# A change to a kernel

A Trainium2 kernel in raw Bass. Each change is traced through the code before it is run; then its result is given, and at the end why.

## The inputs

The reference program's inputs, by name, type and shape:

~~~text
x: float32 [6250, 128]
src: int32 [206250]
dst: int32 [206250]
edge_attr_2: float32 [206250, 2]
edge_type_50: int32 [206250]
L0_gnn_W: float32 [128, 256]
L0_gnn_b: float32 [128]
L1_gnn_W_src: float32 [128, 128]
L1_gnn_att_src: float32 [1, 4, 32]
L1_gnn_att_dst: float32 [1, 4, 32]
L1_gnn_W_res: float32 [128, 128]
L1_gnn_bias: float32 [128]
L1_gnn_gamma: float32 [128]
L1_gnn_beta: float32 [128]
L2_gnn_bases: float32 [4, 128, 128]
L2_gnn_comps: float32 [50, 4]
L2_gnn_alpha: float32 [50, 1]
L3_gnn_W1: float32 [258, 128]
L3_gnn_b1: float32 [128]
L3_gnn_gamma: float32 [128]
L3_gnn_beta: float32 [128]
L3_gnn_W2: float32 [128, 128]
L3_gnn_b2: float32 [128]
~~~

## The kernel

This version passes the check below. Parts that the changes do not touch are left out, as marked.

~~~python
from contextlib import ExitStack
import concourse.bass as bass
from concourse import mybir
ALU = mybir.AluOpType
ACT = mybir.ActivationFunctionType
AX_X = mybir.AxisListType.X
F32 = mybir.dt.float32
I32 = mybir.dt.int32
U16 = mybir.dt.uint16
BF16 = mybir.dt.bfloat16
ds = bass.ds
P = 128
TILE_SHIFT = 7
PAIR_SHIFT = 8
FEAT = 128
HEADS = 4
CH = FEAT // HEADS
PAIR = 2
GROUP = 4
# ... lines 20 to 23 left out
ABSENT = 1e30
SMALL = 1e-20
def gnn_program(nc, x, src, dst, edge_attr, edge_type, L0_W, L0_b, L1_W_src, L1_att_src, L1_att_dst,
# ... lines 27 to 31 left out
    BUCKETS = TILES + 1
# ... lines 33 to 42 left out
    MAPC = -(-PAIRS // P)
    GROUPS = CHUNKS // GROUP
    NAT_GROUPS = COLS // GROUP
    assert COLS % GROUP == 0 and FULL == P - 1
    RELS, BASES = L2_comps.shape
    DREC = 2
# ... lines 49 to 52 left out
    XROW = FEAT + 1 + DREC
    DUMPS = RING * GROUP * P
    ROW = FEAT + HEADS
    SCORES = 3 * HEADS
# ... lines 57 to 67 left out
    with ExitStack() as ctx:
        def sb(name, shape, dt=F32):
            return ctx.enter_context(nc.sbuf_tensor(name, shape, dt))[:]
        sem_names = []
        def sem(name):
            sem_names.append(name)
            return ctx.enter_context(nc.semaphore(name))
        NAT = (5 + KEYS + NREC) * COLS
        LAYERS = BUCKETS * FEAT * (1 + BASES)
        FILL_CHUNKS = 60
        region = sb("region", [P, max(NAT + FILL_CHUNKS * XROW, LAYERS)])
# ... lines 79 to 85 left out
        X = region[:, 0:at].rearrange("p (t f) -> p t f", f=FEAT)
# ... lines 87 to 93 left out
        rel_late = region[:, BUCKETS * FEAT:late]
        rel_ahead = region[:, late:LAYERS]
        comps_t = region[:, LAYERS:LAYERS + BASES * RELS].rearrange("p (b r) -> p b r", b=BASES)
        rows8 = region[:, at:at + WAVE * GROUP * ROW].rearrange("p (r u k) -> p r u k", r=WAVE, u=GROUP)[:, :, :, 0:XROW]
        kind_at = at + WAVE * GROUP * ROW
        kind_hot = region[:, kind_at:kind_at + GROUP * RELS].rearrange("p (u r) -> p u r", u=GROUP)
        kind_at += GROUP * RELS
        kind_coef = region[:, kind_at:kind_at + GROUP * BASES * RELS].rearrange("p (u b r) -> p u b r", u=GROUP, b=BASES)
        squares = region[:, at:at + TILES * FEAT].rearrange("p (t f) -> p t f", f=FEAT)
        Pt_flat = region[:, at:at + BUCKETS * FEAT]
        Pt = Pt_flat.rearrange("p (t f) -> p t f", f=FEAT)
        at += BUCKETS * FEAT
# ... lines 106 to 111 stand in the diff
        wide = sb("wide", [P, RING, GROUP, P])
        sq = sb("sq", [P, 2, GROUP, P])
        stD = sb("staged_dst", [P, RING, GROUP, DREC])
        stS = sb("staged_src", [P, RING, GROUP, SREC])
        stN = sb("staged_nat", [P, RING, GROUP, NREC])
# ... lines 117 to 119 left out
        coefs = sb("coefs", [P, 2, GROUP, BASES])
# ... lines 121 to 128 left out
        mapD = sb("map_dst", [1, P * MAPC], U16)
        mapS = sb("map_src", [1, P * MAPC], U16)
        iota16 = sb("iota16", [P, P], BF16)
        ident16 = sb("ident16", [P, P], BF16)
        iota = sb("iota", [P, P])
        diff = sb("diff", [P, P])
        ident = sb("ident", [P, P])
# ... lines 136 to 143 left out
        comps = sb("comps", [P, RELS, BASES])
        alpha = sb("alpha", [P, RELS])
# ... lines 146 to 148 left out
        col = sb("col", [P, BUCKETS])
        col2 = sb("col2", [P, BUCKETS])
        root = sb("root", [P, P])
        att = sb("att", [P, BUCKETS, SCORES])
        selfw = sb("selfw", [P, BUCKETS, HEADS])
# ... lines 154 to 160 stand in the diff
        attcol = sb("attcol", [P, 2])
        W0 = sb("W0", [P, 2, FEAT])
        W_src = sb("W_src", [P, FEAT + SCORES])
        W_res = sb("W_res", [P, FEAT])
        bases = sb("bases", [P, BASES, FEAT])
# ... lines 166 to 182 left out
        banks = [ctx.enter_context(nc.psum_tensor(f"bank{i}", [P, 512], F32))[:] for i in range(8)]
        padS = hot.rearrange("p q u n -> p (q u n)")
# ... lines 185 to 191 left out
        WAVE_ROUNDS = [-(-(GROUPS - r) // WAVE) for r in range(WAVE)]
        hot16 = hot.rearrange("p q u n -> p (q u n)").bitcast(BF16)[:, 0:RING * GROUP * P].rearrange(
            "p (q u n) -> p q u n", q=RING, u=GROUP)
        key_hot = hotT.rearrange("p q u n -> p (q u n)").bitcast(BF16)[:, 0:RING * KEYS * GROUP * BUCKETS].rearrange(
            "p (q k u t) -> p q k u t", q=RING, k=KEYS, u=GROUP)
# ... lines 197 to 202 stand in the diff
        def pair_out(q, j, width):
            return banks[q % 2][:, j * ROW:j * ROW + width]
        s_const = sem("const_ready")
        s_setup = sem("setup_steps")
        s_keys = sem("keys_loaded")
# ... lines 208 to 242 left out
        presets = []
        class Pass:
# ... lines 245 to 265 left out
            def gathered(self, i):
                return i * (16 * GROUP) + (16 * GROUP + self.gathered0)
        s_node = {what: sem(f"nodes_{what}") for what in ("start", "fetched", "turned", "copied", "product", "taken")}
# ... lines 269 to 275 left out
        def when(i, q, more=0):
            return 4 * i + (q + more)
# ... lines 278 to 282 left out
        def pipeline(eng, stages, groups=GROUPS, ring=RING):
            stages = [(*stage, groups)[:3] for stage in stages]
            ahead = max(lead for _, lead, _ in stages)
            last = (groups - ahead) // ring
            def step(i, q, within=groups):
                for f, lead, n in stages:
                    g = q + lead
                    if not isinstance(i, int):
                        if n >= within:
                            f(i + g // ring if g >= ring else i, g % ring)
                    elif 0 <= ring * i + g < n:
                        f((ring * i + g) // ring, g % ring)
            def loop(i0, i1, within):
                with eng.Fori(i0, i1) as i:
                    for q in range(ring):
                        step(i, q, within)
            for s in range(-ahead, ring):
                step(s // ring, s % ring)
            short = min(n for _, _, n in stages)
            if short < groups:
                until = min((n - lead) // ring for _, lead, n in stages if n == short)
                loop(1, until, short)
                for q in range(ring):
                    step(until, q)
                loop(until + 1, last, groups)
            else:
                loop(1, last, groups)
            for s in range(last * ring, groups):
                step(s // ring, s % ring)
        s_staged = [sem(f"records_staged{q}") for q in range(RING)]
        s_gathered = [sem(f"rows_gathered{q}") for q in range(RING)]
        p0 = Pass("l0", "hot turned hotT summed", None, gathers=False)
        p0b = Pass("l0b", "hot summed", p0, loads=0, gathers=False)
        p1a = Pass("l1a", "hot turned hotT spread weighted", p0b)
        p1b = Pass("l1b", "hot turned hotT spread used weighted scaled summed", p1a, loads=1, gathers=False)
        p2 = Pass("l2", "hot scaled used", p1b)
        p3a = Pass("l3a", "hot turned hotT summed", p2)
        p3b = Pass("l3b", "hot weighted summed", p3a, gathers=False)
        s_payload = sem("l0_payload_copied")
        s_rows = sem("l0_rows_ready")
        s_rscat = [sem(f"l0_rows_scattered{q}") for q in range(RING)]
        s_degsum = sem("l0_degrees_summed")
        s_degadd = sem("l0_degrees_added")
# ... lines 326 to 331 stand in the diff
        s_recT = sem("l3a_records_turned")
        s_recTc = sem("l3a_records_copied")
        s_square = sem("l3a_squares")
        s_sqsum = sem("l3a_squares_summed")
# ... lines 336 to 340 left out
        s_col_out = sem("l3b_scale_turned")
        for s in s_hstored + s_rows_stored:
            presets.append((s, 16))
        for ps in (p0b, p1b, p3a, p3b):
# ... lines 345 to 350 stand in the diff
                    (p1a.weighted, 2 * PAIRS_OF_GROUP), (s_max, PAIRS_OF_GROUP * RING),
                    (p1b.spread, 2), (p1b.used, 2), (s_exp, 2), (s_last_base, RING),
                    (p2.used, 2 * GROUP), (p2.scaled, GROUP * RING), (s_square, RING), (s_sqsum, 2)]
        n0 = NodeLoop(None, sources=2)
        n1a = NodeLoop(n0)
        n1b = NodeLoop(n1a)
        n2 = NodeLoop(n1b, sources=BASES, turn=False)
# ... lines 358 to 361 left out
        presets += [(s, 16) for s in s_cstored]
# ... lines 363 to 373 left out
        def _(sp):
            def load_by_partition(flat, width, to, done):
                body = flat[0:FULL * COLS * width].rearrange("(p n) -> p n", p=FULL)
                most = FULL // 16 * 16
                sp.dma_start(to[0:most], body[0:most]).then_inc(done, 16)
                sp.dma_start(to[most:FULL], body[most:FULL]).then_inc(done, 16)
                sp.dma_start(to[FULL:FULL + 1, 0:REST * width],
                             flat[FULL * COLS * width:].rearrange("(p n) -> p n", p=1)).then_inc(done, 16)
# ... lines 382 to 415 left out
            sp.dma_start(xp_table[PAD_NODE:NODES, FEAT:ROW], zeros[:, 0:HEADS]).then_inc(s_table0, 16)
            sp.wait_ge(s_fill, 16 * S_FILLS)
            sp.wait_ge(s_fields, 4)
            def stage_nat(i, q):
# ... lines 420 to 423 left out
                sp.dma_start(stN[:, q], natS[:, ds(16 * i + 4 * q, 4), :]).then_inc(s_nstage[q], 16)
# ... lines 425 to 431 left out
            def stage_records(ps, st, view, also=None):
                def stage(i, q):
                    if not (isinstance(i, int) and i == 0):
# ... lines 435 to 438 left out
                        else:
                            sp.wait_ge(ps.hot, when(i, q, -3))
                        if ps is p1a:
                            sp.wait_ge(s_rows_stored[q], 16 * i + 16)
                        elif ps is p2:
                            sp.wait_ge(s_gathered[q], i * (16 * GROUP) + ps.gathered0)
                    sp.dma_start(st[:, q], view[:, ds(16 * i + 4 * q, 4), :]).then_inc(s_staged[q], 16)
                pipeline(sp, [(stage, 0)] + ([(also, 0)] if also is not None else []))
            def load_rows(i, q):
                sp.wait_ge(p1b.summed, when(i, q, 1))
                sp.dma_start(G[:, q], xp_edges[:, ds(16 * i + 4 * q, 4), :]).then_inc(s_rows_loaded[q], 16)
# ... lines 450 to 452 left out
            def load_x_rows(i, r):
                if not (isinstance(i, int) and i == 0):
                    sp.wait_ge(p0b.summed, wave(i, r, RING + 1 - WAVE))
                sp.dma_start(rows8[:, r], rows_view[:, ds(32 * i + 4 * r, 4), :]).then_inc(s_wave[r], 16)
# ... lines 457 to 460 left out
            sp.dma_start(table[:, :, FEAT:ROW], att[:, 0:TILES, 2 * HEADS:SCORES]).then_inc(s_stored, 16)
# ... lines 462 to 466 left out
            for q in range(RING):
                sp.wait_ge(s_gathered[q], p1a.gathered1)
# ... lines 469 to 491 left out
            def load_hidden(i, r):
# ... lines 493 to 497 left out
                if not (isinstance(i, int) and i == 0):
                    sp.wait_ge(p3b.summed, wave(i, r, RING + 1 - WAVE))
                sp.dma_start(hid(r), hidden[:, ds(32 * i + 4 * r, 4), :]).then_inc(s_wave[r], 16)
# ... lines 501 to 506 left out
        def _(pool):
# ... lines 508 to 529 left out
            def scatter_rows(i, q):
                pool.wait_ge(s_payload, when(i, q, 1))
                pool.wait_ge(s_rows, when(i, q, 3))
# ... lines 533 to 539 left out
            def gather_rows(ps, st, table, width):
                def gather(i, q):
                    if ps is p1a:
                        pool.wait_ge(s_rows_stored[q], 16 * i + 16)
                        if not (isinstance(i, int) and i == 0):
                            pool.wait_ge(p1a.spread, 8 * i + (2 * q - 6))
# ... lines 546 to 549 left out
                    for u in range(GROUP):
                        pool.indirect_dma_start(out=G[:, q, u, 0:width], out_offset=None, in_=table,
                                                in_offset=offset(st[:, q, u, 0:1].bitcast(I32))
                                                ).then_inc(s_gathered[q], 16)
# ... lines 554 to 561 left out
            def gather_q(i, r):
# ... lines 563 to 567 left out
                for u in range(GROUP):
                    pool.indirect_dma_start(out=G[:, q, u, 0:FEAT], out_offset=None, in_=q_table,
                                            in_offset=offset(stM[:, h, q, u, 0:1].bitcast(I32))
                                            ).then_inc(s_gathered[q], 16)
            pipeline(pool, [(gather_q, 0)], ring=WAVE)
        @block.scalar
        def _(act):
# ... lines 575 to 582 left out
            for t in range(BUCKETS + 1):
                if t >= 2:
                    act.wait_ge(s_sign, t - 1)
                act.activation(sign_junk[:, t % 2], key_tiles[:, 1], ACT.Sign,
                               scale=2.0, bias=half_step[:, t:t + 1], accum_out=signs[:, t:t + 1]
                               ).then_inc(s_sign, 1)
            act.activation(natS[:, :, 0].bitcast(I32), key_d, ACT.Copy).then_inc(s_fields, 1)
            act.activation(natS[:, :, MOVED].bitcast(I32), key_s, ACT.Copy).then_inc(s_fields, 1)
            act.wait_ge(s_kinds, 96)
            act.activation(natS[:, :, KIND], kind, ACT.Copy).then_inc(s_fields, 1)
            act.activation(natS[:, :, ATTR:ATTR + 2], attr_in, ACT.Copy).then_inc(s_fields, 1)
# ... lines 594 to 607 left out
            act.dma_start(mapD, mapD_dram.rearrange("(a c) -> a c", a=1)).then_inc(s_maps, 16)
            act.dma_start(mapS, mapS_dram.rearrange("(a c) -> a c", a=1)).then_inc(s_maps, 16)
            act.wait_ge(s_w_tr, 1)
            act.activation(W0.rearrange("p k f -> p (k f)"), banks[0][:, 0:2 * FEAT], ACT.Copy).then_inc(s_w_copied, 1)
            act.activation(W_src[:, 0:FEAT], banks[0][:, 2 * FEAT:3 * FEAT], ACT.Copy).then_inc(s_w_copied, 1)
            act.activation(W_res, banks[0][:, 3 * FEAT:4 * FEAT], ACT.Copy).then_inc(s_w_copied, 1)
            act.wait_ge(s_w_tr, 2)
            act.activation(W_src[:, FEAT:FEAT + SCORES], banks[1][:, 0:SCORES], ACT.Copy).then_inc(s_w_copied, 1)
            def feed(nl, sources, turn=True):
                n = len(sources)
                def fetch(t2, r):
                    act.wait_ge(nl.turned if turn else nl.product, t2 * 2 + (r + 1 + (nl.turned0 if turn else nl.done0)))
                    for k, a in enumerate(sources):
                        act.activation(xs[:, r, k:k + 1, :], a[:, ds(t2 * 2 + r, 1), 0:FEAT], ACT.Copy
                                       ).then_inc(nl.fetched, 1)
                def bring_back(t2, r):
                    act.wait_ge(nl.turned, t2 * 2 + (r + 3 + nl.turned0))
                    act.wait_ge(nl.product, t2 * 2 + (r + 1 + nl.done0))
                    act.activation(xT[:, r, 0:n, :], banks[r][:, 0:n * P].rearrange("p (k f) -> p k f", k=n),
# ... lines 627 to 645 stand in the diff
                act.wait_ge(s_degsum, when(i, q, 1))
                act.activation(hotT[:, q % 2].rearrange("p u n -> p (u n)"), turned16[q % 2], ACT.Copy
                               ).then_inc(p0.hotT, 1)
            def take_rows(i, q):
                act.wait_ge(p0.summed, when(i, q, 3))
                if not (isinstance(i, int) and i == 0):
                    act.wait_ge(s_rscat[q], 64 * i)
                act.activation(G[:, q, :, 0:FEAT], banks[q % 2].rearrange("p (u f) -> p u f", u=GROUP), ACT.Copy
                               ).then_inc(s_rows, 1)
            def store_coefs(i, q):
                act.wait_ge(s_coef, 12 * i + (3 * q + 3))
                act.dma_start(recS_dram.rearrange("(p c) k -> p c k", p=P)[:, ds(16 * i + 4 * q, 4), SREC - BASES:SREC],
                              coefs[:, q % 2]).then_inc(s_cstored[q % 2], 16)
            pipeline(act, [(turn_back, 1), (take_rows, 0), (store_coefs, 0)])
            feed(n0, [X, acc])
# ... lines 661 to 676 stand in the diff
            take_root(BUCKETS)
            def scale_hot(i, q):
                act.wait_ge(p2.hot, when(i, q, 1))
                for u in range(GROUP):
                    act.wait_ge(p2.used, 16 * i + (4 * q + u + 5))
                    for b in range(BASES - 1):
                        ins = act.activation(wide[:, u, b, :], hot[:, q, u, :], ACT.Copy,
                                             scale=stS[:, q, u, 4 + b:5 + b])
                    ins.then_inc(p2.scaled, 1)
            pipeline(act, [(scale_hot, 0)])
            feed(n2, [rel_acc[:, :, b * P:(b + 1) * P] for b in range(BASES)], turn=False)
            take_root(TILES)
            feed(n3a, [X])
            def copy_hotT_records(i, r):
                act.wait_ge(p3a.turned, wave(i, r, 5))
                act.wait_ge(p3a.summed, wave(i, r, 3))
                act.activation(hotT[:, r % 2].rearrange("p u n -> p (u n)"), banks[4 + r % 2], ACT.Copy
                               ).then_inc(p3a.hotT, 1)
                if r % RING == 0:
                    h = r // RING
                    act.wait_ge(s_recT, 2 * i + (h + 1))
                    act.wait_ge(p3a.summed, wave(i, r, RING - WAVE + RING))
                    act.activation(recT[:, h], banks[6 + h][:, 0:P], ACT.Copy).then_inc(s_recTc, 1)
            def square(i, r):
                act.wait_ge(s_sqsum, wave(i, r, 1))
                act.wait_ge(p3a.added, 16 * i + (2 * r + 10))
                act.activation(sq[:, r % 2], wide[:, r % RING], ACT.Square).then_inc(s_square, 1)
                act.dma_start(hidden[:, ds(32 * i + 4 * r, 4), :], wide[:, r % RING]).then_inc(s_hstored[r % RING], 16)
# ... lines 705 to 709 left out
        def _(pe):
            def load_tiles(row, i, q):
                _, v = nc.values_load_multi_w_load_instructions(
                    row[0:1, ds(8 * i + 2 * q, 2)], engines=[mybir.EngineType.PE], min_val=0,
                    max_val=BUCKETS - 1, skip_runtime_bounds_check_because="the maps hold tiles")
                return v
# ... lines 716 to 722 left out
            def raise_totals(i, q):
                pe.wait_ge(s_key_hot, when(i, q, 1))
# ... lines 725 to 742 left out
            for k in range(4):
                ins = pe.transpose(banks[0][:, k * P:(k + 1) * P], raw[:, k, :], ident)
            ins.then_inc(s_w_tr, 1)
# ... lines 746 to 749 left out
            def scatter_hot(ps, width, ready=None):
                def f(i, q):
                    pe.wait_ge(ps.hot, when(i, q, 1))
                    pe.wait_ge(ps.added, 8 * i + (2 * q + 6))
                    if ready is None:
                        pe.wait_ge(s_gathered[q], ps.gathered(i))
                    else:
                        pe.wait_ge(ready, when(i, q, 1))
                    for u in range(GROUP):
                        ins = pe.matmul(pair_out(q, u // PAIR, width), hot[:, q, u, :], G[:, q, u, 0:width],
                                        start=(u % PAIR == 0), stop=(u % PAIR == PAIR - 1))
                    ins.then_inc(ps.summed, 1)
# ... lines 762 to 776 stand in the diff
                for u in range(GROUP):
                    ins = pe.transpose(turned16[q % 2][:, u * P:(u + 1) * P], hot16[:, q, u, :], ident16)
                ins.then_inc(p0.turned, 1)
            def expand_x(i, q):
                pe.wait_ge(p0.hotT, when(i, q, 3))
                pe.wait_ge(s_rows, when(i, q, 1))
                tiles = load_tiles(mapS, i, q)
                for u in range(GROUP):
                    ins = pe.matmul(banks[q % 2][:, u * P:(u + 1) * P], hotT[:, q % 2, u, :],
                                    X[:, ds(tiles[u // PAIR], 1), :], start=True, stop=True)
                ins.then_inc(p0.summed, 1)
            pe.wait_ge(s_x, 32)
            pipeline(pe, [(turn_src, 1), (expand_x, 0)])
            def sum_rows(i, r):
                q = r % RING
                pe.wait_ge(p0b.hot, wave(i, r, 1))
                pe.wait_ge(p0b.added, 16 * i + (2 * r + 6))
                for u in range(GROUP):
                    ins = pe.matmul(pair_out(q, u // PAIR, FEAT + 1), hot[:, q, u, :], rows8[:, r, u, 0:FEAT + 1],
                                    start=(u % PAIR == 0), stop=(u % PAIR == PAIR - 1))
                ins.then_inc(p0b.summed, 1)
            pipeline(pe, [(sum_rows, 0)], ring=WAVE)
            def node_loop(nl, n, product, turn=True):
                def turn_tile(t2, r):
                    pe.wait_ge(nl.fetched, t2 * (2 * n) + (n * r + n + nl.fetched0))
                    pe.wait_ge(nl.copied, t2 * 2 + (r + 1 + nl.turned0))
                    for k in range(n):
                        ins = pe.transpose(banks[r][:, k * P:(k + 1) * P], xs[:, r, k, :], ident)
                    ins.then_inc(nl.turned, 1)
# ... lines 806 to 820 left out
            def spread_scores(i, q):
                pe.wait_ge(s_gathered[q], p1a.gathered(i))
                for j in range(PAIRS_OF_GROUP):
                    pe.wait_ge(p1a.weighted, 8 * i + (2 * q + j + 3))
                    for h in range(HEADS):
                        for c in range(PAIR):
                            at_ = (h % 2) * PAIR_EDGES + c * P
                            score = G[:, q, PAIR * j + c, FEAT + h:FEAT + h + 1]
# ... lines 829 to 845 stand in the diff
                pe.matmul(banks[4][:, 0:FEAT], ones, a[:, 0, 0:FEAT], start=True, stop=False)
                with pe.Fori(1, TILES - 1) as t:
                    pe.matmul(banks[4][:, 0:FEAT], ones, a[:, ds(t, 1), 0:FEAT], start=False, stop=False)
                pe.matmul(banks[4][:, 0:FEAT], ones[0:LAST, :], a[0:LAST, TILES - 1, 0:FEAT],
                          start=False, stop=True).then_inc(s_bn_out, 1)
            def relation_sums(i, q):
                pe.wait_ge(s_gathered[q], p2.gathered(i))
                pe.wait_ge(s_last_base, when(i, q, 5))
                wide_bases = (BASES - 1) * P
                for u in range(GROUP):
                    first, final = u % PAIR == 0, u % PAIR == PAIR - 1
                    to = banks[2 * (q % 2) + u // PAIR]
                    pe.wait_ge(p2.scaled, 16 * i + (4 * q + u + 17))
                    if first:
                        pe.wait_ge(p2.added, 8 * i + (2 * q + u // PAIR + 5))
                    ins = pe.matmul(to[:, 0:wide_bases], G[:, q, u, 0:FEAT],
                                    wide[:, u, 0:BASES - 1].rearrange("p b n -> p (b n)"), start=first, stop=final)
                    if final:
                        for v in range(u - PAIR + 1, u + 1):
                            ins = pe.matmul(to[:, wide_bases:], G[:, q, v, 0:FEAT], sq[:, q % 2, v, :],
                                            start=(v == u - PAIR + 1), stop=(v == u))
                    ins.then_inc(p2.used, 1)
            pipeline(pe, [(relation_sums, 0)])
            def product2(to, r):
                for b in range(BASES):
                    ins = pe.matmul(to[:, 0:FEAT], xs[:, r, b, :], bases[:, b, :],
# ... lines 872 to 889 left out
            def turn_hot16(i, r):
                pe.wait_ge(p3a.hot, wave(i, r, 1))
                pe.wait_ge(p3a.hotT, wave(i, r, 1))
                for u in range(GROUP):
                    ins = pe.transpose(banks[4 + r % 2][:, u * P:(u + 1) * P], hot[:, r % RING, u, :], ident)
                ins.then_inc(p3a.turned, 1)
            def hidden_edges(i, r):
                h, q = r // RING, r % RING
                pe.wait_ge(p3a.hotT, wave(i, r, 3))
                pe.wait_ge(s_recTc, 2 * i + (h + 1))
                pe.wait_ge(p3a.added, 16 * i + (2 * r + 6))
                tiles = load_tiles(mapS, 2 * i + h, q)
                to = banks[r % 2]
                pe.matmul(to, recT[:, h], sel[:, q].rearrange("p u f -> p (u f)"), start=True, stop=False)
                for u in range(GROUP):
                    ins = pe.matmul(to[:, u * P:(u + 1) * P], hotT[:, r % 2, u, :],
                                    Pt[:, ds(tiles[u // PAIR], 1), :], start=False, stop=(u == GROUP - 1))
                ins.then_inc(p3a.summed, 1)
# ... lines 908 to 917 left out
            def scatter_hidden(i, r):
                q = r % RING
                pe.wait_ge(p3b.hot, wave(i, r, 1))
                pe.wait_ge(p3b.added, 16 * i + (2 * r + 6))
                pe.wait_ge(p3b.weighted, wave(i, r, 1))
                for u in range(GROUP):
                    ins = pe.matmul(pair_out(q, u // PAIR, FEAT), hot[:, q, u, :], hid(r)[:, u, :],
                                    start=(u % PAIR == 0), stop=(u % PAIR == PAIR - 1))
                ins.then_inc(p3b.summed, 1)
            pe.wait_ge(s_col_in, 1)
            pe.transpose(banks[4][:, 0:P], scale_row, ident).then_inc(s_col_out, 1)
# ... lines 929 to 931 left out
        def _(dve):
            steps = [0]
            def then(ins):
                steps[0] += 1
                ins.then_inc(s_step, 1)
                dve.wait_ge(s_step, steps[0])
            def load_tiles(row, i, q):
                _, v = nc.values_load_multi_w_load_instructions(
                    row[0:1, ds(8 * i + 2 * q, 2)], engines=[mybir.EngineType.DVE], min_val=0,
                    max_val=BUCKETS - 1, skip_runtime_bounds_check_because="the maps hold tiles")
                return v
# ... lines 943 to 946 left out
            dve.memset(region[:, 2 * COLS:5 * COLS], 0.0).then_inc(s_step, 1)
# ... lines 948 to 971 left out
            with dve.Fori(0, BUCKETS) as t:
                dve.wait_ge(s_cnt, t + 1)
                dve.tensor_scalar(wide.rearrange("p q u n -> p (q u n)")[:, 0:COLS], key_tiles[:, 0], iota[:, ds(t, 1)],
                                  0.0, ALU.is_equal, ALU.add, accum_out=cnt[:, ds(t, 1)]).then_inc(s_cnt, 1)
# ... lines 976 to 1053 left out
            for j in range(SCORES):
                h = j % HEADS
                part = slice(CH * h, CH * (h + 1))
# ... lines 1057 to 1069 left out
            def hot_of(ps, st, free):
                def f(i, q):
                    free(i, q)
                    dve.wait_ge(s_staged[q], ps.staged(i))
                    dve.tensor_tensor((hot16 if ps in (p0, p1a) else hot)[:, q], iota4,
                                      st[:, q, :, 1:2].to_broadcast([P, GROUP, P]), ALU.is_equal
                                      ).then_inc(ps.hot, 1)
                return f
            def free_when_summed(ps):
                return lambda i, q: dve.wait_ge(ps.summed, when(i, q, 1))
            def free_when_turned(ps):
                return lambda i, q: dve.wait_ge(ps.turned, when(i, q, 1))
            def add_sums(ps, row, width):
                def f(i, q):
                    tiles = load_tiles(row, i, q)
                    dve.wait_ge(ps.summed, when(i, q, 5))
                    for j in range(PAIRS_OF_GROUP):
                        dve.wait_ge(ps.added, 8 * i + (2 * q + j + 8))
                        to = acc[:, ds(tiles[j], 1), 0:width]
                        dve.tensor_tensor(to, to, pair_out(q, j, width).unsqueeze(1), ALU.add).then_inc(ps.added, 1)
                return f
# ... lines 1091 to 1096 left out
            def edge_coefs(i, q):
# ... lines 1098 to 1108 left out
                dve.tensor_reduce(coefs[:, q % 2], kind_coef, AX_X, ALU.add).then_inc(s_coef, 1)
            def add_degrees(i, q):
                tiles = load_tiles(mapS, i, q)
                dve.wait_ge(p0.hotT, when(i, q, 3))
                dve.tensor_reduce(deg_part[:, q % 2], hotT[:, q % 2].rearrange("p (j u) n -> p j (u n)", u=PAIR),
                                  AX_X, ALU.add).then_inc(s_degsum, 1)
                dve.wait_ge(s_degsum, when(i, q, 3))
# ... lines 1116 to 1123 left out
            def hot_of_rows(i, r):
                q = r % RING
                dve.wait_ge(p0b.summed, wave(i, r, 1))
                dve.wait_ge(s_wave[r], 16 * i + 16)
                dve.tensor_tensor(hot[:, q], iota4, rows8[:, r, :, XROW - 1:XROW].to_broadcast([P, GROUP, P]), ALU.is_equal
                                  ).then_inc(p0b.hot, 1)
            def add_rows(i, r):
                tiles = load_tiles(mapD, 2 * i + r // RING, r % RING)
                dve.wait_ge(p0b.summed, wave(i, r, 5))
# ... lines 1133 to 1160 left out
                def f(t2, r):
                    dve.wait_ge(nl.product, t2 * 2 + (r + 3 + nl.done0))
                    take(t2 * 2 + r, banks[2 + r])
# ... lines 1164 to 1177 left out
            then(dve.tensor_tensor(Xt, Xt, over_nodes(rows["b0"]), ALU.add))
            layer_norm()
            then(dve.memset(acc_flat, 0.0))
            def take1(t, bank):
                dve.tensor_scalar(acc[:, ds(t, 1), 0:FEAT], bank[:, 0:FEAT].unsqueeze(1), 0.0, None, ALU.add)
# ... lines 1183 to 1188 stand in the diff
                        dve.wait_ge(p1a.hotT, when(i, q, 3))
                    dve.wait_ge(p1a.spread, 8 * i + (2 * q + j + 1))
                    dve.sem_inc(s_seen, 1)
                    for h in range(HEADS):
                        at_ = (h % 2) * PAIR_EDGES
                        ins = dve.tensor_tensor_reduce(
                            out=wide[:, h, 2 * j:2 * j + 2, :], in0=banks[2 * j + h // 2][:, at_:at_ + PAIR_EDGES]
                            .rearrange("p (u n) -> p u n", u=PAIR), in1=hotT[:, q % 2, PAIR * j:PAIR * (j + 1), :],
                            scale=1.0, scalar=-ABSENT, op0=ALU.add, op1=ALU.max,
                            accum_out=chunk_max[:, q % 2, j, h:h + 1])
                    ins.then_inc(p1a.weighted, 1)
                return f
            tiles_now = {}
            def raise_max(j):
                def f(i, q):
                    if j == 0:
                        tiles_now[0] = load_tiles(mapD, i, q)
                    dve.wait_ge(p1a.weighted, 8 * i + (2 * q + j + 5))
                    dve.wait_ge(s_max, 8 * i + (2 * q + j + 8))
                    to = att[:, ds(tiles_now[0][j], 1), HEADS:2 * HEADS]
# ... lines 1209 to 1215 stand in the diff
            then(dve.scalar_tensor_tensor(out=a_max, in0=selfw, scalar=0.2, in1=selfw, op0=ALU.mult, op1=ALU.max))
            then(dve.tensor_tensor(selfw, a_dst, a_src, ALU.add))
            then(dve.scalar_tensor_tensor(out=selfw2, in0=selfw, scalar=0.2, in1=selfw, op0=ALU.mult, op1=ALU.max))
            then(dve.tensor_tensor(selfw, selfw2, a_max, ALU.subtract))
            dve.sem_inc(s_self, 1)
            dve.wait_ge(s_selfexp, 1)
            for h in range(HEADS):
# ... lines 1223 to 1249 stand in the diff
            then(dve.reciprocal(selfw2, selfw))
            for h in range(HEADS):
                then(dve.tensor_tensor(acc[:, 0:TILES, h * CH:(h + 1) * CH], acc[:, 0:TILES, h * CH:(h + 1) * CH],
                                       selfw2[:, 0:TILES, h:h + 1].to_broadcast([P, TILES, CH]), ALU.mult))
            node_loop(n1b, add_to(acc, n1b))
# ... lines 1255 to 1258 left out
            then(dve.tensor_tensor(acc_t, acc_t, over_nodes(mean_row), ALU.subtract))
# ... lines 1260 to 1280 left out
            def add_relations(i, q):
                tiles = load_tiles(mapS, i, q)
# ... lines 1283 to 1287 left out
            def scale_last(i, q):
                dve.wait_ge(p2.hot, when(i, q, 1))
# ... lines 1290 to 1292 left out
            def free_when_scaled(i, q):
                dve.wait_ge(p2.scaled, 16 * i + (4 * q + 4))
                dve.wait_ge(s_last_base, when(i, q, 1))
# ... lines 1296 to 1303 left out
            def take3(t, bank):
                dve.tensor_scalar(Pt[:, ds(t, 1), :], bank[:, 0:FEAT].unsqueeze(1), 0.0, None, ALU.add)
                dve.tensor_scalar(acc[:, ds(t, 1), 0:FEAT], bank[:, FEAT:2 * FEAT].unsqueeze(1), 0.0, None, ALU.add).then_inc(n3a.taken, 1)
# ... lines 1307 to 1323 left out
            def hot_of_round(ps, to, before, free):
                def f(i, r):
                    h, q = r // RING, r % RING
                    free(i, r)
                    if q == 0:
                        dve.wait_ge(s_round[h], 16 * i + (16 + 16 * before[h]))
                    dve.tensor_tensor(to[:, q], iota4, stM[:, h, q, :, 1:2].to_broadcast([P, GROUP, P]), ALU.is_equal
                                      ).then_inc(ps.hot, 1)
                return f
            def make_hidden(i, r):
                q = r % RING
                dve.wait_ge(p3a.summed, wave(i, r, 5))
                dve.wait_ge(s_gathered[q], (32 * GROUP) * i + (16 * GROUP * (r // RING + 1) + p3a.gathered0))
                dve.wait_ge(s_hstored[q], 32 * i + (16 * (r // RING) + 16))
                dve.wait_ge(s_square, wave(i, r, 1))
                dve.tensor_tensor(wide[:, q], banks[r % 2].rearrange("p (u n) -> p u n", u=GROUP),
                                  G[:, q, :, 0:FEAT], ALU.add).then_inc(p3a.added, PAIRS_OF_GROUP)
            pipeline(dve, [(hot_of_round(p3a, hot, (0, 0), lambda i, r: dve.wait_ge(p3a.turned, wave(i, r, 1))), 3),
# ... lines 1342 to 1356 left out
            def floor_hidden(i, r):
                dve.wait_ge(s_wave[r], 16 * i + (16 + 16 * WAVE_ROUNDS[r]))
                dve.tensor_tensor(hid(r), hid(r), over_nodes(floor_row, GROUP), ALU.max
                                  ).then_inc(p3b.weighted, 1)
            def add_hidden(i, r):
                tiles = load_tiles(mapS, 2 * i + r // RING, r % RING)
                dve.wait_ge(p3b.summed, wave(i, r, 5))
# ... lines 1364 to 1367 left out
            pipeline(dve, [(hot_of_round(p3b, hot, ROUNDS_OF, lambda i, r: dve.wait_ge(p3b.summed, wave(i, r, 1))), 3),
# ... lines 1369 to 1409 left out
~~~

## The check

Each version is built for the chip and then run in the instruction-level simulator with its race detector on. The run must end, and the outputs must be finite and agree with the reference within bounds. A version can fail by a data race, a semaphore race, a deadlock, NaN or inf, wrong values, a read of memory that it has not written, or a refusal by the build. The simulator fills memory that was never written with NaN and refuses most reads of bytes that still belong to an earlier tile.

## Change 1, to the kernel above

~~~diff
--- before.py
+++ after.py
@@ -106,6 +106,11 @@
         weighted_pq = region[:, at:at + TILES * FEAT].rearrange("p (t f) -> p t f", f=FEAT)
         at += TILES * FEAT
         weighted_q = region[:, at:at + TILES * FEAT].rearrange("p (t f) -> p t f", f=FEAT)
+        SPLIT = 3
+        PIECES = SPLIT * HEADS
+        att3_at = LAYERS + BASES * RELS
+        att3 = region[:, att3_at:att3_at + BUCKETS * PIECES].bitcast(BF16).rearrange(
+            "p (t s k h) -> p t s k h", s=2, k=SPLIT, h=HEADS)
         G = sb("gathered", [P, RING, GROUP, ROW])
         hot = sb("hot", [P, RING, GROUP, P])
         hotT = sb("hotT", [P, 2, GROUP, P])
@@ -154,7 +159,6 @@
         selfw2 = sb("selfw2", [P, BUCKETS, HEADS])
         chunk_max = sb("chunk_max", [P, 2, GROUP, HEADS])
         e_sum = sb("e_sum", [P, 2, GROUP, HEADS])
-        e_lrelu = sb("e_lrelu", [P, 2, GROUP, HEADS])
         e_arg = sb("e_arg", [P, 2, GROUP, HEADS])
         raw = sb("raw", [P, 4, FEAT])
         blockdiag = sb("blockdiag", [P, SCORES])
@@ -197,6 +201,10 @@
         key_pos = sq.rearrange("p q u n -> p q (u n)")[:, :, 0:KEYS * GROUP * BUCKETS].rearrange(
             "p q (k u t) -> p q k u t", k=KEYS, u=GROUP)
         running = banks[2][:, 0:KEYS * GROUP * BUCKETS].rearrange("p (k u t) -> p k u t", k=KEYS, u=GROUP)
+        plain16 = sq.rearrange("p q u n -> p (q u n)").bitcast(BF16)[:, 0:2 * GROUP * P].rearrange(
+            "p (q u n) -> p q u n", q=2, u=GROUP)
+        cast16 = wide.rearrange("p q u n -> p (q u n)").bitcast(BF16)[:, 0:2 * GROUP * P].rearrange(
+            "p (q u n) -> p q u n", q=2, u=GROUP)
         turned16 = [banks[4 + k].bitcast(BF16)[:, 0:GROUP * P] for k in range(2)]
         def hid(r):
             return wide[:, r] if r < RING else G[:, r - RING, :, 0:FEAT]
@@ -326,6 +334,10 @@
         s_rows_stored = [sem(f"l1a_rows_stored{q}") for q in range(RING)]
         s_rows_loaded = [sem(f"l1b_rows_loaded{q}") for q in range(RING)]
         s_max = sem("l1a_max_taken")
+        s_plain = sem("l1a_plain_turned")
+        s_score = sem("l1a_scores_of_edges")
+        s_edge = sem("l1a_edge_steps")
+        s_cast = sem("l1b_hot_cast")
         s_self = sem("l1_self_arg")
         s_selfexp = sem("l1_self_exp")
         s_exp = sem("l1b_exp")
@@ -345,6 +357,7 @@
             presets.append((ps.summed, RING))
         for ps in (p0, p1a, p3a):
             presets.append((ps.turned, RING))
+        presets += [(p1b.turned, 2), (s_plain, 2), (s_score, 2)]
         for ps in (p0, p1a, p1b, p3a):
             presets.append((ps.hotT, 2))
         presets += [(p0.summed, 2), (s_rows, 2), (s_degsum, 2), (s_key_done, RING), (s_degadd, PAIRS_OF_GROUP),
@@ -627,19 +640,24 @@
                                    ACT.Copy).then_inc(nl.copied, 1)
                 act.wait_ge(nl.start, nl.start0 + 1)
                 pipeline(act, [(fetch, 1)] + ([(bring_back, 0)] if turn else []), groups=TILES, ring=2)
-            def copy_hotT(ps, scale=1.0, bias=0.0):
-                def f(i, q):
-                    act.wait_ge(ps.turned, when(i, q, 1 if ps is p1b else 5))
-                    if ps is p1a:
-                        act.wait_ge(p1a.weighted, 8 * i + (2 * q + 2))
-                    elif ps is p1b:
-                        act.wait_ge(ps.spread, when(i, q, 1))
-                    else:
-                        act.wait_ge(ps.summed, when(i, q, 3))
-                    act.activation(hotT[:, q % 2].rearrange("p u n -> p (u n)"),
-                                   turned16[q % 2] if ps is p1a else banks[4 + q % 2], ACT.Copy,
-                                   scale=scale, bias=bias).then_inc(ps.hotT, 1)
-                return f
+            def plain_hotT(i, q):
+                act.wait_ge(p1a.turned, when(i, q, 5))
+                act.wait_ge(s_score, when(i, q, 1))
+                act.activation(plain16[:, q % 2].rearrange("p u n -> p (u n)"), turned16[q % 2], ACT.Copy
+                               ).then_inc(s_plain, 1)
+            def absent_hotT(i, q):
+                act.wait_ge(p1a.weighted, 8 * i + (2 * q + 2))
+                act.activation(hotT[:, q % 2].rearrange("p u n -> p (u n)"), turned16[q % 2], ACT.Copy,
+                               scale=ABSENT, bias=-ABSENT).then_inc(p1a.hotT, 1)
+            def cast_hot(i, q):
+                act.wait_ge(p1b.hot, when(i, q, 1))
+                act.wait_ge(p1b.turned, when(i, q, 1))
+                act.activation(cast16[:, q % 2], hot[:, q], ACT.Copy).then_inc(s_cast, 1)
+            def copy_hotT(i, q):
+                act.wait_ge(p1b.turned, when(i, q, 3))
+                act.wait_ge(p1b.spread, when(i, q, 1))
+                act.activation(plain16[:, q % 2].rearrange("p u n -> p (u n)"), turned16[q % 2], ACT.Copy
+                               ).then_inc(p1b.hotT, 1)
             def turn_back(i, q):
                 act.wait_ge(p0.turned, when(i, q, 5))
                 act.wait_ge(p0.summed, when(i, q, 1))
@@ -661,16 +679,16 @@
             take_root(TILES)
             feed(n1a, [X])
             def store_rows(i, q):
-                act.wait_ge(s_gathered[q], p1a.gathered(i))
+                act.wait_ge(s_edge, 12 * i + (3 * q + 3))
                 act.dma_start(xp_edges[:, ds(16 * i + 4 * q, 4), :], G[:, q]).then_inc(s_rows_stored[q], 16)
-            pipeline(act, [(store_rows, 1), (copy_hotT(p1a, ABSENT, -ABSENT), 2)])
+            pipeline(act, [(plain_hotT, 2), (absent_hotT, 2), (store_rows, 0)])
             act.wait_ge(s_self, 1)
             act.activation(selfw2, selfw, ACT.Exp).then_inc(s_selfexp, 1)
             def exponentials(i, q):
                 act.wait_ge(p1b.used, when(i, q, 3))
                 act.wait_ge(s_rows_loaded[q], 16 * i + 16)
                 act.activation(G[:, q, :, FEAT:ROW], e_arg[:, q % 2], ACT.Exp).then_inc(s_exp, 1)
-            pipeline(act, [(copy_hotT(p1b), 3), (exponentials, 2)])
+            pipeline(act, [(exponentials, 2), (cast_hot, 4), (copy_hotT, 3)])
             feed(n1b, [X])
             take_root(FEAT)
             take_root(TILES)
@@ -762,15 +780,20 @@
                 return f
             def turn_hot(ps):
                 def f(i, q):
-                    pe.wait_ge(ps.hot, when(i, q, 1))
+                    pe.wait_ge(ps.hot if ps is p1a else s_cast, when(i, q, 1))
                     pe.wait_ge(ps.hotT, when(i, q, 1))
                     for u in range(GROUP):
-                        if ps is p1a:
-                            ins = pe.transpose(turned16[q % 2][:, u * P:(u + 1) * P], hot16[:, q, u, :], ident16)
-                        else:
-                            ins = pe.transpose(banks[4 + q % 2][:, u * P:(u + 1) * P], hot[:, q, u, :], ident)
+                        ins = pe.transpose(turned16[q % 2][:, u * P:(u + 1) * P],
+                                           hot16[:, q, u, :] if ps is p1a else cast16[:, q % 2, u, :], ident16)
                     ins.then_inc(ps.turned, 1)
                 return f
+            def pick_pieces(i, q, side, done):
+                tiles = load_tiles(mapD, i, q)
+                for u in range(GROUP):
+                    ins = pe.matmul(banks[6 + q % 2][:, PIECES * u:PIECES * (u + 1)], plain16[:, q % 2, u, :],
+                                    att3[:, ds(tiles[u // PAIR], 1), side].rearrange("p t k h -> p (t k h)"),
+                                    start=True, stop=True)
+                ins.then_inc(done, 1)
             def turn_src(i, q):
                 pe.wait_ge(p0.hot, when(i, q, 1))
                 pe.wait_ge(p0.hotT, when(i, q, 1))
@@ -829,17 +852,18 @@
                             ins = pe.matmul(banks[2 * j + h // 2][:, at_:at_ + P], score.to_broadcast([P, P]),
                                             ident, start=True, stop=True)
                     ins.then_inc(p1a.spread, 1)
-            pipeline(pe, [(turn_hot(p1a), 2), (spread_scores, 0)])
+            def score_dst(i, q):
+                pe.wait_ge(s_plain, when(i, q, 3))
+                if not (isinstance(i, int) and i == 0 and q < 2):
+                    pe.wait_ge(s_edge, 12 * i + (3 * q - 5))
+                pick_pieces(i, q, 0, s_score)
+            pipeline(pe, [(turn_hot(p1a), 2), (score_dst, 0), (spread_scores, 0)])
             def score_edges(i, q):
                 pe.wait_ge(p1b.hotT, when(i, q, 3))
                 pe.wait_ge(p1b.used, when(i, q, 1))
-                tiles = load_tiles(mapD, i, q)
-                for u in range(GROUP):
-                    ins = pe.matmul(banks[6 + q % 2][:, 2 * HEADS * u:2 * HEADS * (u + 1)], hotT[:, q % 2, u, :],
-                                    att[:, ds(tiles[u // PAIR], 1), 0:2 * HEADS], start=True, stop=True)
-                ins.then_inc(p1b.spread, 1)
+                pick_pieces(i, q, 1, p1b.spread)
             pe.wait_ge(s_selfexp, 2)
-            pipeline(pe, [(score_edges, 2), (turn_hot(p1b), 3), (scatter_hot(p1b, ROW, p1b.weighted), 1)])
+            pipeline(pe, [(score_edges, 2), (scatter_hot(p1b, ROW, p1b.weighted), 1), (turn_hot(p1b), 3)])
             node_loop(n1b, 1, product_of(W_res, FEAT))
             for k, a in enumerate((acc, squares)):
                 pe.wait_ge(s_bn_in, k + 1)
@@ -1183,6 +1207,25 @@
                 dve.tensor_scalar(att[:, ds(t, 1), :], bank[:, FEAT:FEAT + SCORES].unsqueeze(1), 0.0, None, ALU.add).then_inc(n1a.taken, 1)
             node_loop(n1a, take1)
             dve.sem_inc(s_tables, 1)
+            def split_scores(side, part):
+                rest = part
+                for k in range(SPLIT):
+                    piece = att3[:, :, side, k, :]
+                    then(dve.tensor_copy(piece, rest))
+                    if k < SPLIT - 1:
+                        then(dve.tensor_tensor(selfw2, rest, piece, ALU.subtract))
+                        rest = selfw2
+            split_scores(0, att[:, :, 0:HEADS])
+            def sum_pieces(q):
+                return banks[6 + q % 2][:, 0:GROUP * PIECES].rearrange("p (u k h) -> p u h k", u=GROUP, k=SPLIT)
+            def edge_scores(i, q):
+                dve.wait_ge(s_score, when(i, q, 3))
+                dve.tensor_reduce(e_sum[:, q % 2], sum_pieces(q), AX_X, ALU.add).then_inc(s_edge, 1)
+                dve.wait_ge(s_edge, 12 * i + (3 * q + 1))
+                dve.tensor_tensor(e_arg[:, q % 2], e_sum[:, q % 2], G[:, q, :, FEAT:ROW], ALU.add).then_inc(s_edge, 1)
+                dve.wait_ge(s_edge, 12 * i + (3 * q + 2))
+                dve.scalar_tensor_tensor(out=G[:, q, :, FEAT:ROW], in0=e_arg[:, q % 2], scalar=0.2, in1=e_arg[:, q % 2],
+                                         op0=ALU.mult, op1=ALU.max).then_inc(s_edge, 1)
             def max_of_pair(j):
                 def f(i, q):
                     if j == 0:
@@ -1209,7 +1252,7 @@
                     dve.tensor_tensor(to, to, chunk_max[:, q % 2, j:j + 1, :], ALU.max).then_inc(s_max, 1)
                 return f
             pipeline(dve, [(hot_of(p1a, stD, free_when_turned(p1a)), 4), (max_of_pair(0), 1), (raise_max(0), 0),
-                           (max_of_pair(1), 1), (raise_max(1), 0)])
+                           (max_of_pair(1), 1), (edge_scores, 1), (raise_max(1), 0)])
             dve.wait_ge(s_max, 2 * GROUPS + 8)
             a_dst, a_max, a_src = (att[:, :, k * HEADS:(k + 1) * HEADS] for k in range(3))
             then(dve.tensor_tensor(selfw, a_dst, a_max, ALU.add))
@@ -1223,27 +1266,23 @@
                 then(dve.tensor_tensor(acc[:, 0:TILES, h * CH:(h + 1) * CH], acc[:, 0:TILES, h * CH:(h + 1) * CH],
                                        selfw2[:, 0:TILES, h:h + 1].to_broadcast([P, TILES, CH]), ALU.mult))
             then(dve.tensor_copy(acc[:, :, FEAT:ROW], selfw2))
+            split_scores(1, a_max)
             dve.sem_inc(s_selfexp, 1)
             def edge_args(i, q):
                 dve.wait_ge(p1b.spread, when(i, q, 3))
                 dve.wait_ge(s_exp, when(i, q, 1))
                 dve.wait_ge(s_rows_loaded[q], 16 * i + 16)
-                sc = banks[6 + q % 2][:, 0:GROUP * 2 * HEADS].rearrange("p (u k) -> p u k", u=GROUP)
-                dve.tensor_tensor(e_sum[:, q % 2], G[:, q, :, FEAT:ROW],
-                                  sc[:, :, 0:HEADS], ALU.add).then_inc(p1b.scaled, 1)
-                dve.wait_ge(p1b.scaled, 8 * i + (2 * q + 1))
-                dve.scalar_tensor_tensor(out=e_lrelu[:, q % 2], in0=e_sum[:, q % 2], scalar=0.2,
-                                         in1=e_sum[:, q % 2], op0=ALU.mult, op1=ALU.max).then_inc(p1b.scaled, 1)
-                dve.wait_ge(p1b.scaled, 8 * i + (2 * q + 2))
-                dve.tensor_tensor(e_arg[:, q % 2], e_lrelu[:, q % 2], sc[:, :, HEADS:2 * HEADS], ALU.subtract
+                dve.tensor_reduce(e_sum[:, q % 2], sum_pieces(q), AX_X, ALU.add).then_inc(p1b.scaled, 1)
+                dve.wait_ge(p1b.scaled, when(i, q, 1))
+                dve.tensor_tensor(e_arg[:, q % 2], G[:, q, :, FEAT:ROW], e_sum[:, q % 2], ALU.subtract
                                   ).then_inc(p1b.used, 1)
             def weight_rows(i, q):
                 dve.wait_ge(s_exp, when(i, q, 3))
                 r = G[:, q, :, 0:FEAT].rearrange("p u (h c) -> p u h c", h=HEADS)
                 dve.tensor_tensor(r, r, G[:, q, :, FEAT:ROW].unsqueeze(3).to_broadcast([P, GROUP, HEADS, CH]),
                                   ALU.mult).then_inc(p1b.weighted, 1)
-            pipeline(dve, [(weight_rows, 1), (hot_of(p1b, stD, free_when_summed(p1b)), 3),
-                           (add_sums(p1b, mapD, ROW), 0), (edge_args, 2)])
+            pipeline(dve, [(edge_args, 2), (hot_of(p1b, stD, free_when_summed(p1b)), 4), (weight_rows, 1),
+                           (add_sums(p1b, mapD, ROW), 0)])
             dve.wait_ge(p1b.added, 2 * GROUPS + 8)
             then(dve.tensor_scalar(selfw, acc[:, :, FEAT:ROW], 1e-16, None, ALU.add))
             then(dve.tensor_scalar(selfw[:, TILES:BUCKETS, :], selfw[:, TILES:BUCKETS, :], 1.0, None, ALU.max))
~~~

### Trace

1. Hunks in diff order.
 - att3: a bf16 view of `region` from `LAYERS + BASES*RELS`, `BUCKETS*12` words.
 - `e_lrelu` is removed.
 - plain16 views half of `sq`; cast16 views half of `wide`.
 - New semaphores s_plain, s_score, s_edge, s_cast; presets of 2 for p1b.turned, s_plain, s_score.
 - ACT: plain_hotT, absent_hotT, cast_hot, copy_hotT; store_rows waits s_edge, lead 1 to 0.
 - PE: turn_hot is bf16 in both passes; pick_pieces fills banks 6/7; score_dst is added; orders change.
 - DVE: split_scores, edge_scores, a shorter edge_args, reordered p1b stages with hot_of lead 4.

2. Shapes. att3 has BUCKETS·12 words, which is BUCKETS·24 bf16 and equals t·2·3·4. One side of one tile gives 12 columns. Four matmuls write columns 0–11, 12–23, 24–35 and 36–47 of a bank, each closed with start and stop, so clearing has_written loses no data. `sum_pieces` reads the same u,k,h order and reduces k. plain16 and cast16 need 1024 bf16, or 512 words; `sq` holds 1024 words per partition and `wide` 2048. Both matmul operands are bf16.

3. Can att3 meet live bytes or leave `region`? The printed layer views end at LAYERS, and comps_t ends exactly where att3 starts. The size is `max(NAT + 60*XROW, LAYERS)`, with COLS and the omitted views unseen. comps_t already needs room past LAYERS, so the first term is the larger. The sum cannot be formed; no overlap is shown.

4. Who writes att3 before PE reads it? split_scores(0) runs after node_loop n1a, each step under `then`. The last take1 write of `att` would need a wait inside node_loop; its tail is omitted, but `dve.sem_inc(s_tables, 1)` publishes `att` there. score_dst(0) waits s_plain >= 3 (preset 2), which needs plain_hotT(0), then turned >= 5, turn_hot(0), and hot 0, issued by DVE after the split. Side 1 is written before `dve.sem_inc(s_selfexp, 1)`, and PE waits for 2. selfw2 was already copied into acc under `then` when side 1 reuses it. That ordering is complete.

5. p1a slots. plain(g) waits turned g+5 (preset 4, group g turned) and s_score g+1 (preset 2, group g-2 scored). At g=0 these are 5 and 1; at g=6, 11 and 7. absent(g) waits weighted 2g+2, preset 4, so group g-2 is weighted. Could PE turn g+2 overwrite turned16 while plain(g) reads it? PE waits p1a.hotT g+3, raised by absent(g), the instruction after plain(g) on ACT. The Trainium skill's PSUM page gives ScalarE a strict FIFO queue, and scale_hot likewise increments only on the last of each u's activations. The overlap does not arise.

6. Banks 6/7 in p1a. score_dst(g) waits s_edge 3g-5: at g=2 that is 1, the reduce of group 0; at g=6, 13, the reduce of group 4. Groups 0 and 1 skip the wait. spread uses banks 0–3 and turning uses 4 and 5. The DVE reduce of g waits s_score g+3. No two engines share a bank unordered.

7. Does edge_scores overwrite the scores spread_scores still reads from G? On DVE edge_scores(g) follows max_of_pair(1)(g), which waits p1a.spread 2g+2, both pairs of g. PE reads have ended, and the max still sees raw source scores. The gathered data reach DVE through that same wait. The steps wait 3g+1 and 3g+2 between them, so e_sum and e_arg are not read stale, which the Trainium skill's VectorE page warns about. store_rows(g) waits 3g+3, all three steps. The next gather waits s_rows_stored. So the stored row holds the leaky sum once.

8. p1a progress. At step t, PE does turn(t+2), score(t), spread(t); ACT does plain and absent(t+2), store(t); DVE does hot(t+4), max0(t+1), raise0(t), max1(t+1), edge(t+1), raise1(t). max0(t+1) needs spread(t+1), PE step t+1. That step needs hot(t+3) from DVE t-1, plain and absent(t+1) from ACT t-1, edge(t-1) from DVE t-2 and weighted(t) from DVE t-1. absent(t+2) needs weighted(t), DVE t-1; store(t) needs edge(t), DVE t-1. Gather g needs store g-4. No cycle.

9. p1b slots. cast(g) waits hot g+1 and turned g+1 (preset 2, so g-2 left cast16). turn(g) waits s_cast g+1 and hotT g+1, so the copy of g-2 has left the bank. copy(g) waits turned g+3 and spread g+1. score(g) waits hotT g+3 and used g+1. At g=0: 1,1; 1,1; 3,1; 3,1. At g=5: 6,6; 6,6; 8,6; 8,6. Each matches its preset. Could hot slot g be rewritten before cast(g) reads it? hot(g+4) waits for summed g, after weighted, exp, used, spread, hotT, turned and cast of g. It cannot.

10. edge_args: scaled now rises once per group and the wait is g+1, so the reduce has finished before subtraction and before p1b.used. e_arg is reused after s_exp g+1. exp(g) overwrites the G scores only after used g+3. G already holds the leaky value, so subtracting a_max matches the old formula.

11. p1b progress. PE step t: score(t+2), scatter(t+1), turn(t+3). ACT: exp(t+2), cast(t+4), copy(t+3). DVE: edge_args(t+2), hot(t+4), weight(t+1), add(t). score(t+2) needs copy of ACT t-1; edge_args(t+2) needs that score; exp(t+2) needs edge_args. cast(t+4) needs hot(t+4), needing summed t from PE t-1. turn(t+3) needs cast of ACT t-1, and copy(t+3) follows it. scatter(t+1) needs weight(t+1), which needs exp(t+1) of ACT t-1, and sums added through t-1. SP's load_rows(t+3), ahead of stage(t+4), needs summed t-1. The prologue from step -4 starts with hot(0), cast(0), then turn(0), copy(0). The last loop trip stays within `groups - 1`.

12. Pass boundaries. `wide` is last written by p1a maxima, finished before DVE issues p1b.hot; cast16 follows. plain16 is rewritten after s_self, when every edge_scores is done. p1b's fp32 hot over hot16 comes after all turning. SP's wait before reading xp_edges is partly omitted, but stores still raise the same semaphores to the same totals.

13. Values. Three bf16 pieces with fp32 remainders keep about 24 bits, and a one-hot product adds nothing else. The pad bucket is split too.

14. Weighing: no fault is found. The riskiest access is DVE's write into G scores beside PE's reads, closed by `dve.wait_ge(p1a.spread, 8 * i + (2 * q + j + 1))` with j = 1. What remains is unseen room in `region` and the semaphore total. A pass is expected.

Verdict before the run: it passes the check (chance of passing: 82 in 100).

### Result

The version passed the check.

## Why change 1 passed

A near version deadlocked:

~~~text
DeadlockException: Deadlock detected!
simulate(): machine quiescent with 6 timeline(s) still parked — deadlock:
  Core 0: ACT waits for DVE, DVE waits for ACT.
  The program has branches, so an instruction said to be still to come may never run.
  Core 0: ACT is stuck at I-2367 (EventSemaphore, just before kernel.py:655): l1b_hot (Sem171) is 2 and must be >= 3. DVE I-9440 (TensorTensor, kernel.py:1098) would add 1, but comes 2 instructions after I-9437, where DVE is stuck; 9 more instructions would add to it.
[cut]
~~~

From that version to this one:

~~~diff
--- before.py
+++ after.py
@@ -689,5 +689,5 @@
                 act.wait_ge(s_rows_loaded[q], 16 * i + 16)
                 act.activation(G[:, q, :, FEAT:ROW], e_arg[:, q % 2], ACT.Exp).then_inc(s_exp, 1)
-            pipeline(act, [(cast_hot, 4), (copy_hotT, 3), (exponentials, 2)])
+            pipeline(act, [(exponentials, 2), (cast_hot, 4), (copy_hotT, 3)])
             feed(n1b, [X])
             take_root(FEAT)
@@ -864,5 +864,5 @@
                 pick_pieces(i, q, 1, p1b.spread)
             pe.wait_ge(s_selfexp, 2)
-            pipeline(pe, [(score_edges, 2), (turn_hot(p1b), 3), (scatter_hot(p1b, ROW, p1b.weighted), 1)])
+            pipeline(pe, [(score_edges, 2), (scatter_hot(p1b, ROW, p1b.weighted), 1), (turn_hot(p1b), 3)])
             node_loop(n1b, 1, product_of(W_res, FEAT))
             for k, a in enumerate((acc, squares)):
@@ -1282,6 +1282,6 @@
                 dve.tensor_tensor(r, r, G[:, q, :, FEAT:ROW].unsqueeze(3).to_broadcast([P, GROUP, HEADS, CH]),
                                   ALU.mult).then_inc(p1b.weighted, 1)
-            pipeline(dve, [(weight_rows, 1), (hot_of(p1b, stD, free_when_summed(p1b)), 3),
-                           (add_sums(p1b, mapD, ROW), 0), (edge_args, 2)])
+            pipeline(dve, [(edge_args, 2), (hot_of(p1b, stD, free_when_summed(p1b)), 4), (weight_rows, 1),
+                           (add_sums(p1b, mapD, ROW), 0)])
             dve.wait_ge(p1b.added, 2 * GROUPS + 8)
             then(dve.tensor_scalar(selfw, acc[:, :, FEAT:ROW], 1e-16, None, ALU.add))
~~~

The easiest place to break was the order of stages in the second pass. The passing kernel puts each step's exponentials ahead of the cast of a later group with `pipeline(act, [(exponentials, 2), (cast_hot, 4), (copy_hotT, 3)])`. It also makes the one-hot as early as the cast needs it, with `pipeline(dve, [(edge_args, 2), (hot_of(p1b, stD, free_when_summed(p1b)), 4), ...`.

The near version put `cast_hot` first on ACT at lead 4, with `hot_of` at lead 3 on DVE behind `weight_rows`. At step -2 ACT starts with the cast of group 2 and needs `l1b_hot` >= 3. DVE makes that one-hot at step -1, after `weight_rows` of group 0. That waits for `s_exp` >= 3, which needs `exponentials` of group 0, queued on ACT behind the cast. The message gives ACT at 2 and needing 3. DVE is stuck shortly before the TensorTensor that would add 1, likely at the `s_exp` wait, since the message does not name its semaphore.

In the passing order DVE issues hot 2 at step -2 after `edge_args` of group 0, which needs work led by copy 0 at ACT step -3, and SP's first `load_rows`. The rule, from the code and the message, is that a later stage on a blocked in-order queue cannot release that queue. Each of the changed lists alone was not run.

On a chip. No chip run of this version is shown, and a pass in the simulator leaves that open.

The trace in hindsight. The forecast was right. Step 11 decided it: it places `cast(t+4)` and `hot(t+4)` in the same step, with `weight(t+1)` needing `exp(t+1)` of ACT t-1, and starts the prologue at -4. It did not single out the ACT order, exponentials before cast, as a protection. One statement is false: step 1 says that `cast16` views half of `wide`, but by step 2's own numbers it takes 512 of 2048 words, a quarter. The verdict does not rest on it, since the view still fits. Step 3 inferred the room in `region` from `comps_t` while COLS and other views were left out; step 4 leaned on the omitted tail of `node_loop`, and step 12 on a partly omitted wait on SP. The pass settles these doubts for the simulator only.

To carry over. When a conversion stage is added to a software pipeline, compare its lead with its producer's lead, then follow each engine's order through the first prologue steps to see whether its wait sits ahead of the work that releases the producer.
